# A change to a kernel

A Trainium2 kernel in raw Bass for eight cores. Each change is traced through the code before it is run; then its result is given, and at the end why.

## The inputs

From the reference program:

~~~python
kernel_name = 'mk_decoder_preln_d1_seqx_r2_6950f6'
~~~

The reference program's inputs, by name, type and shape, before any split over the cores:

~~~text
x: float32 [16, 100, 512]
ctx_1024: float32 [16, 722, 512]
L0_attn_qkv_w: float32 [1536, 512]
L0_attn_qkv_b: float32 [1536]
L0_attn_out_w: float32 [512, 512]
L0_attn_out_b: float32 [512]
L0_attn_decay_alpha: float32 [16]
L0_xattn_W_qkv: float32 [512, 1536]
L0_xattn_W_proj: float32 [512, 512]
L0_xattn_b_proj: float32 [512]
L0_ffn_router_w: float32 [16, 512]
L0_ffn_router_b: float32 [16]
L0_ffn_expert_w: float32 [16, 512, 512]
~~~

## The kernel

This version passes the check below. Parts that the changes do not touch are left out, as marked.

~~~python
from contextlib import ExitStack
import concourse.bass as bass
from concourse import mybir
F32 = mybir.dt.float32
F16 = mybir.dt.float16
ALU = mybir.AluOpType
ACT = mybir.ActivationFunctionType
AX = mybir.AxisListType
P = 128
NCORES = 8
B, T, D = 16, 100, 512
LB = B // NCORES
NTK = LB * T
S = 722
H, HD = 16, 32
E = 16
KD = D // P
HB = P // HD
NC = -(-S // P)
CS = [min(P, S - c * P) for c in range(NC)]
SH = S // 2
VW = 2 * HD + 1
NU = LB * KD
NSTEP = NU * NC
SROWS = 3 * HD
PADQ = P - T
WS = 64.0
SCALE = float(HD) ** -0.5
LN_EPS = 1e-5
EPS = 1e-10
BIG = 3.0e38
PR = 4
PV_LAG = PR - 1
NRAW = 4
ESLOTS = 7
BANKS = 8
WARM_UP = 20
IDLE_PRODUCTS = 3
PIECES = [("qkv", 0, KD), ("qkv", 1, KD), ("qkv", 2, KD), ("ctx0", 0, KD // 2), ("ctx0", 1, KD // 2), ("xqkv", 1, KD),
          ("xqkv", 2, KD), ("wo", 0, KD), ("xqkv", 0, KD), ("ctx1", 0, KD // 2), ("ctx1", 1, KD // 2), ("wp", 0, KD)]
PIECES += [("expert", e, KD) for e in range(E)]
CHUNKS = [(i, kd) for i, (_, _, n) in enumerate(PIECES) for kd in range(n)]
PIECE = {(name, k): i for i, (name, k, _) in enumerate(PIECES)}
def chunks_to(piece):
    return sum(n for _, _, n in PIECES[:piece + 1])
def chunks_of(piece):
    return range(chunks_to(piece) - PIECES[piece][2], chunks_to(piece))
NH = 7
STEPS = [(u, c) for u in range(NU) for c in range(NC)]
STD_AT, NORM_AT, TURN_AT, ROUTE_AT = (5, 2), (5, 3), (5, 4), (6, 0)
def after(step, n):
    return STEPS[STEPS.index(step) + n]
IDLE_AT = ((5, 1), (5, 2), (5, 3))
POINTS = [f"M{j}" for j in range(HB + 1)] + STEPS
DEALT = [
    ("M0", 2, [("K", 4, 0), ("K", 4, 1)]),
    ("M4", 1, [("K", 5, 0)]),
    ((0, 0), 2, [("K", 5, 1), ("V", 1, 0), ("K", 6, 0), ("K", 6, 1), ("K", 7, 0), ("K", 7, 1)]),
    ((2, 0), 3, [("V", 1, 1), ("V", 1, 2), ("V", 1, 3), ("V", 1, 4), ("V", 1, 5)]), ((4, 3), KD, [("X", 0)]),
    (TURN_AT, 1, [("T", 0)]), (ROUTE_AT, 1, [("R", 0)]), ((6, 1), 2, [("E", 0), ("E", 1), ("E", 2)]),
    ((7, 1), 1, [("G", 0), ("I", 0)]), ((7, 3), 2, [("E", 3)]),
]
FILL_AT = {}
for _point, _units in (
        ("F1", [("K", 0, 0), ("K", 0, 1)]), ("F2", [("K", 1, 0)]), ("F3", [("K", 1, 1)]), ("F4", [("V", 0, 0)]),
        ("F5", [("V", 0, 1)]), ("F6", [("V", 0, 2)]), ("F7", [("V", 0, 3)]), ("F8", [("V", 0, 4), ("K", 2, 0)]),
        ("F9", [("K", 2, 1)]), ("F10", [("K", 3, 0), ("K", 3, 1), ("V", 0, 5)])):
    FILL_AT[_point] = [(unit, 0, 1) for unit in _units]
for _first, _parts, _units in DEALT:
    _i = POINTS.index(_first)
    for _k, _unit in enumerate(_units):
        for _part in range(_parts):
            FILL_AT.setdefault(POINTS[_i + _k * _parts + _part], []).append((_unit, _part, _parts))
for _point, _units in (
        ("tail1", [("E", 4)]), ("tail2", [("X", 1)]), ("tail3", [("E", 5)]), ("tail4", [("T", 1), ("E", 6)]),
        ("tail5", [("R", 1)]), ("tail6", [("G", 1), ("I", 1)])):
    FILL_AT[_point] = [(unit, 0, 1) for unit in _units]
EVACUATE_AT = {}
for _point, _units in FILL_AT.items():
    for _unit, _part, _parts in _units:
        if _part == _parts - 1:
            _at = (POINTS + ["tail1"])[POINTS.index(_point) + 1] if _point in POINTS else _point
            EVACUATE_AT.setdefault(_at, []).append(_unit)
FILL = [unit for units in FILL_AT.values() for unit, part, _ in units if part == 0]
FILL_NO = {unit: i for i, unit in enumerate(FILL)}
TURNED = [u for u in FILL if u[0] in "KVT"]
LATER = [u for u in FILL if u[0] != "E"]
SPLIT_AT = {}
ON_POOL = {i for i, (piece, _) in enumerate(CHUNKS) if PIECES[piece][0].startswith("ctx")}
for _unit, _piece in enumerate([PIECE["wp", 0]] + [PIECE["expert", e] for e in range(NH)]):
    for _c, _chunk in zip((2, 3, 4, 5) if _unit == KD else (1, 3, 4, 5), chunks_of(_piece)):
        SPLIT_AT.setdefault((_unit, _c), []).append(_chunk)
HALF_BANKS = (2, 3, 4, 5, 6, 7, 2)
FULL = list(range(NH, E))
EBANKS = (0, 4, 6, 2)
def decoder_layer(nc, x_in, ctx_in, qkv_w, out_w, xqkv_w, xproj_w, router_w, expert_w, qk_bias, row_bias, decay,
                  ident_in, dist_in, ones_in, y_out):
    gate_dram = nc.dram_tensor("gate_scratch", [LB, E, T], F32, kind="Internal").ap()
    with ExitStack() as stack:
        base = -(-nc.sbuf_base // 64) * 64
        room = nc.sbuf_usable_end - base - 128
        stack.enter_context(nc.sbuf_tensor("slab", [P, room], mybir.dt.uint8))
        cursor = [base]
        def at(name, shape, dt):
            n = mybir.dt.size(dt)
            for s in shape[1:]:
                n *= s
            t = nc.alloc_sbuf_tensor_at(name, shape, dt, offset=cursor[0])
            cursor[0] += -(-n // 32) * 32
            assert cursor[0] <= base + room, (name, cursor[0] - base - room)
            return t
        def pair(name, shape):
            return at(name + "_hi", shape, F16), at(name + "_lo", shape, F16)
        def ring(name, n, shape, dt):
            return [at(f"{name}{i}", shape, dt) for i in range(n)]
        def sem(name):
            return stack.enter_context(nc.semaphore(name))
# ... lines 118 to 123 left out
        X = at("X", [T, LB, D], F32)
        xn = ring("xn", LB, [T, D], F32)
        x2e = xn
        nT_hi, nT_lo = pair("nT", [P, KD, NTK])
        attT_hi, attT_lo = pair("attT", [P, KD, NTK])
        qx_hi, qx_lo = pair("qx", [P, KD, NTK])
        router_raw = at("router_raw", [P, KD, E], F32)
        rT_hi, rT_lo = pair("rT", [P, KD, E])
# ... lines 132 to 146 left out
        raw = ring("raw", NRAW, [P, KD * D], F32)
        wop_hi, wop_lo = pair("wop", [P, KD, D])
        ew = [None] * ESLOTS
        first = cursor[0]
# ... lines 151 to 154 left out
        ctx_hi[1], ctx_lo[1] = pair("ctx1", [P, KD, S])
        gateB = at("gateB", [P, E, NTK], F32)
        assert cursor[0] <= end
        cursor[0] = first
# ... lines 159 to 180 left out
        cursor[0] = first
        acc = at("acc", [P, KD, NTK], F32)
        tmp = ring("tmp", 2, [P, KD, NTK], F32)
        assert cursor[0] <= end
        cursor[0] = end
# ... lines 186 to 188 left out
        KS = ring("KS", 2, [SROWS + 1, HB, 2, S], F16)
        QS = at("QS", [SROWS + 1, HB, KD, NTK], F16)
# ... lines 191 to 198 left out
        kbd = at("kbd", [P, KD, LB, HB, T], F32)
        qT = at("qT", [P, KD, NTK], F32)
        probs = ring("probs", LB, [T, KD, HB * T], F32)
        pT = ring("pT", LB, [T, KD, HB * T], F32)
# ... lines 203 to 207 left out
        psum = stack.enter_context(nc.psum_tensor("psum", [P, BANKS, 512], F32))
# ... lines 209 to 219 left out
            def __init__(self, n):
                self.bn, self.var, self.log, self.rec, self.shift, self.xn, self.tr, self.hi, self.lo, self.bias = (
                    sem(f"ln{n}_{s}") for s in ("bn", "var", "log", "rec", "shift", "xn", "tr", "hi", "lo", "bias"))
# ... lines 223 to 234 left out
        nrm, att_rd, at_tr, at_hi, at_lo = sem("nrm"), sem("att_rd"), sem("at_tr"), sem("at_hi"), sem("at_lo")
# ... lines 236 to 239 left out
        STACK_DMAS = 3
        TOP_STEPS = 16
        def need(eng, s, v):
            if v > 0:
                eng.wait_ge(s, v)
        def filled(eng, unit):
            if unit[0] == "E":
                eng.wait_ge(plain_ev, unit[1] + 1)
            else:
                eng.wait_ge(fill_free, LATER.index(unit) + 1)
        def is_split(eng, piece, kd=None):
            kd = PIECES[piece][2] - 1 if kd is None else kd
            chunks = range(chunks_to(piece - 1) + kd + 1)
            mine = [c for c in chunks if CHUNKS[c][0] == piece]
            if any(c in ON_POOL for c in mine):
                eng.wait_ge(split_lo_pool, sum(c in ON_POOL for c in chunks))
            if any(c not in ON_POOL for c in mine):
                eng.wait_ge(split_lo, sum(c not in ON_POOL for c in chunks))
        def expert_read(eng, e):
            if e < NH:
                eng.wait_ge(half_mm, e + 1)
            else:
                eng.wait_ge(e_mm, e - NH + 1)
        def add_no(e, b=None):
            return b * NH + e if e < NH else (LB - 1) * NH + e
        def normalisation(eng, st, b):
            if st is ln1 and b == 1:
                eng.wait_ge(ln1_xn1, 1)
            else:
                eng.wait_ge(st.xn, b + 1)
        def keys_stacked(eng):
            for p in (NU // 2 - 2, NU // 2 - 1):
                eng.wait_ge(ks_ld[p], 16 * STACK_DMAS)
        def raw_of(piece):
            n = PIECES[piece][2]
            w = S if n < KD else D
            return raw[piece % NRAW][:, 0:n * w].rearrange("p (k n) -> p k n", k=n)
        def split_of(piece):
            name, k, n = PIECES[piece]
            if name == "qkv":
                return wqkv_hi[:, k], wqkv_lo[:, k]
            if name == "xqkv":
                return wx[k][0][:], wx[k][1][:]
            if name == "expert":
                return ew[k % ESLOTS][0][:], ew[k % ESLOTS][1][:]
            if name in ("wo", "wp"):
                return wop_hi[:], wop_lo[:]
            b = int(name[-1])
            return ctx_hi[b][:, k * n:(k + 1) * n, :], ctx_lo[b][:, k * n:(k + 1) * n, :]
        def split_place_free(eng, piece):
# ... lines 290 to 302 left out
            elif name == "expert":
                last = {1: [("K", KD - 1, 1), ("V", 0, NC - 1)], 2: [("K", NU - 1, 1)], 4: [("V", LB - 1, NC - 1)],
                        5: [("K", NU - 1, 1), ("V", LB - 1, NC - 1)]}[k]
                eng.wait_ge(fill_mm, max(FILL_NO[unit] for unit in last) + 1)
        def first_of_engine(chunk):
            return not any((c in ON_POOL) == (chunk in ON_POOL) for c in chunks_of(CHUNKS[chunk][0]) if c < chunk)
        def weight_scale(piece):
            return 1.0 if PIECES[piece][0].startswith("ctx") else WS
        def split3(hi_a, lo_a, hi_b, lo_b):
            return ((hi_a, hi_b), (hi_a, lo_b), (lo_a, hi_b))
        def bank(i, n=P, cols=512):
            return psum[0:n, i, 0:cols]
        def blocks(i, n=P, k=KD, width=P):
            return psum[0:n, i, 0:k * width].rearrange("p (k w) -> p k w", w=width)
        def tokens(b):
            return slice(b * T, b * T + T)
        def fill_bank(unit):
            return FILL_NO[unit] % 2
        def score_bank(m, f2):
            return (4, 6, 2, 4)[m] + f2
        def turn_bank(m, f2):
            return (6, 2, 4, 6)[m] + f2
        ATTEND_BANK, OUT_BANK, LN2_BANK, Q_BANKS, WARM_UP_BANK = 2, 4, 6, (2, 3, 4, 5), 7
        def max_bank(h):
            return (2, 4, 6, 2)[h] if h < HB else 2
# ... lines 328 to 330 left out
            def load(piece):
                if piece >= NRAW:
                    is_split(sp, piece - NRAW)
                name, k, n = PIECES[piece]
                src = {"qkv": qkv_w, "xqkv": xqkv_w, "expert": expert_w, "wo": out_w, "wp": xproj_w,
                       "ctx0": ctx_in[0], "ctx1": ctx_in[1]}[name]
                src = src[k] if name in ("qkv", "xqkv", "expert") else src
                if name.startswith("ctx"):
                    src = src[:, k * n:(k + 1) * n, :]
                sp.dma_start(raw_of(piece), src).then_inc(raw_ld[piece % NRAW], 16)
# ... lines 341 to 354 left out
            def stack_queries():
                for r, part in enumerate((qx_hi, qx_lo, qx_hi)):
                    sp.dma_start(QS[HD * r:HD * r + HD, :, :, :], part[:]).then_inc(qs_ld, 16)
            def stack_keys(p):
                filled(sp, ("K", 2 * p + 1, 1))
                if p >= 2:
                    sp.wait_ge(st_mm, (2 * p - 2) * NC)
                two = slice(2 * p % 4, 2 * p % 4 + 2)
                for r, part in enumerate((k_hi, k_hi, k_lo)):
                    sp.dma_start(KS[p % 2][HD * r:HD * r + HD, :, :, :], part[:, two, :]).then_inc(ks_ld[p], 16)
# ... lines 365 to 374 left out
            def load_next():
                if nxt[0] < len(PIECES):
                    load(nxt[0])
                    nxt[0] += 1
            def send_gates(b):
                filled(sp, ("G", b))
                sp.dma_start(gate_dram[b], gateT[b][:]).then_inc(gate_out, 16)
                sp.wait_ge(gate_out, 16 * (b + 1))
                for part in range(2):
                    es = slice(part * NH, NH if part == 0 else E)
                    sp.dma_start(gateB[:, es, tokens(b)],
                                 gate_dram[b][es, :].partition_broadcast(P)).then_inc(gate_ld[b][part], 16)
# ... lines 387 to 411 left out
            def add_bias(st, b, bias):
                normalisation(pool, st, b)
                pool.tensor_tensor(X[:, b, :], X[:, b, :], bias, ALU.add).then_inc(st.bias, 1)
            def scale_probs(m):
                b, hf = m // 2, m % 2
                pool.wait_ge(s1_rec, m + 1)
                heads = slice(hf * H // 2, (hf + 1) * H // 2)
                pr = probs[b][:].rearrange("q f (j k) -> q (f j) k", j=HB)[:, heads, :]
                pool.tensor_tensor(pr, pr, sm_sum[b][:, heads].unsqueeze(2).to_broadcast([T, H // 2, T]),
                                   ALU.mult).then_inc(s1_nrm, 1)
            def split(chunk):
                piece, kd = CHUNKS[chunk]
                if chunk not in ON_POOL:
                    return
                if first_of_engine(chunk):
                    split_place_free(pool, piece)
                pool.wait_ge(split_hi, chunk + 1)
                hi, lo = split_of(piece)
                pool.tensor_tensor(lo[:, kd, :], raw_of(piece)[:, kd, :], hi[:, kd, :],
                                   ALU.subtract).then_inc(split_lo_pool, 1)
# ... lines 432 to 451 left out
            def add_parts(u):
                pool.wait_ge(nrm, 3 * u + 3)
                need(pool, at_tr, u - 1)
                pool.tensor_tensor(att2[u % 2][:], av_hi[:], av_lo[:], ALU.add).then_inc(att_rd, 1)
# ... lines 456 to 467 left out
            def add_expert(i, cols):
                need(pool, e_add, i)
                a = acc[:, :, cols]
                t = tmp[i % 2][:, :, 0:cols.stop - cols.start]
                pool.tensor_tensor(a, a, t, ALU.add).then_inc(e_add, 1)
# ... lines 473 to 490 left out
        def _(act):
            def split(chunk):
                piece, kd = CHUNKS[chunk]
                if chunk == 0:
                    act.wait_ge(first_ld, 16)
                elif kd == 0 or chunk == KD // 2:
                    act.wait_ge(raw_ld[piece % NRAW], 16 * (piece // NRAW + 1))
                if kd == 0:
                    split_place_free(act, piece)
                last = act.activation(split_of(piece)[0][:, kd, :], raw_of(piece)[:, kd, :], ACT.Copy,
                                      scale=weight_scale(piece))
                last.then_inc(split_hi, 1)
            def split_piece(name, k=0):
                for chunk in chunks_of(PIECE[name, k]):
                    split(chunk)
            def inverse_std(st, b):
                act.wait_ge(st.var, b + 1)
                act.activation(log_var[:, b:b + 1], mv[:, b, 1:2], ACT.Ln, bias=eps_col[0:T, 0:1]).then_inc(st.log, 1)
                act.wait_ge(st.log, b + 1)
                act.activation(rstd[:, b:b + 1], log_var[:, b:b + 1], ACT.Exp, scale=-0.5).then_inc(st.rec, 1)
            def normalised(st, b):
                act.wait_ge(st.shift, b + 1)
                act.activation(xn[b][:], X[:, b, :], ACT.Identity, bias=shift[:, b:b + 1],
                               scale=rstd[:, b:b + 1]).then_inc(st.xn, 1)
            def turned_hi(st, b, bk):
                act.wait_ge(st.tr, b + 1)
                act.activation(nT_hi[:, :, tokens(b)], blocks(bk, width=T), ACT.Copy).then_inc(st.hi, 1)
            act.preload_act_table_set("natural_log_exp_and_others")
            act.wait_ge(eps_set, 1)
# ... lines 520 to 533 left out
            def qk_out(i):
                act.wait_ge(qk_mm, i + 1)
                src = psum[:, 4 + i % 4, 0:NTK]
                if i < KD:
                    act.activation(qT[:, i, :], src, ACT.Identity, bias=qkb_col[:, i:i + 1],
                                   scale=1.0 / WS).then_inc(qk_ev, 1)
                    return
                for j in range(HB // 2):
                    r = slice(HD * j, HD * j + HD)
                    last = act.activation(kbd[r, i - KD, :, j, :], src[r, :].rearrange("p (b t) -> p b t", b=LB),
                                          ACT.Identity, bias=qkb_col[r, i:i + 1], scale=1.0 / WS)
                last.then_inc(k_ev, 1)
# ... lines 546 to 558 left out
            def exponentials(m):
                b, hf = m // 2, m % 2
                act.wait_ge(s1_max, m + 1)
                for h in range(hf * H // 2, (hf + 1) * H // 2):
                    pr = probs[b][:, h // HB, (h % HB) * T:(h % HB + 1) * T]
                    last = act.activation(pr, pr, ACT.Exp, bias=sm_max[b][:, h:h + 1], accum_out=sm_sum[b][:, h:h + 1])
                last.then_inc(s1_exp, 1)
            def turned_probs(m):
                b, hf = m // 2, m % 2
                for f2 in range(2):
                    act.wait_ge(pT_tr, 2 * m + f2 + 1)
                    act.activation(pT[b][:, 2 * hf + f2, :], bank(turn_bank(m, f2), T, HB * T),
                                   ACT.Copy).then_inc(pT_ev, 1)
            def attended_hi(b):
                act.wait_ge(o1_mm, b + 1)
                act.activation(attT_hi[:, :, tokens(b)], blocks(ATTEND_BANK + b, width=T), ACT.Copy).then_inc(o1_hi, 1)
            def evacuate(point):
                for unit in EVACUATE_AT.get(point, []):
# ... lines 577 to 598 left out
                    else:
                        act.activation(nT_hi[:, :, tokens(unit[1])], blocks(bk, width=T), ACT.Copy).then_inc(fill_hi, 1)
            split_piece("xqkv", 1)
            exponentials(0)
# ... lines 603 to 631 left out
            for f in range(KD):
                act.wait_ge(q_mm, f + 1)
                act.activation(qx_hi[:, f, :], bank(Q_BANKS[f], P, NTK), ACT.Copy, scale=1.0 / WS).then_inc(q_hi, 1)
            evacuate("F10")
            act.wait_ge(ident_ld, 16)
            act.activation(ident16[:], ident[0:T, 0:T], ACT.Copy).then_inc(ident_set, 1)
            def max_out(u):
                b, f = u // KD, u % KD
                act.wait_ge(max_tr, u + 1)
                act.activation(QS[SROWS:SROWS + 1, :, f, tokens(b)],
                               psum[SROWS:SROWS + 1, 2, 0:HB * T].rearrange("o (j t) -> o j t", j=HB),
                               ACT.Copy).then_inc(max_ev, 1)
            def attended_again_hi(u):
                b, f = u // KD, u % KD
                act.wait_ge(at_tr, u + 1)
                act.activation(attT_hi[:, f, tokens(b)], psum[:, 6 + u % 2, 300:300 + T], ACT.Copy).then_inc(at_hi, 1)
            def gate_exp(b):
                act.wait_ge(top_dve, b * TOP_STEPS + 2)
                act.activation(ex[:, b, :], ex[:, b, :], ACT.Exp).then_inc(lg_exp, 1)
# ... lines 651 to 653 left out
            for n in range(NSTEP):
# ... lines 655 to 660 left out
                act.activation(P_hi[r][0:m, 0:HB * T], bank(4 + n % 2, m, HB * T), ACT.Exp, scale=SCALE)
                act.activation(P32[r][0:m, :], bank(4 + n % 2, m, HB * T), ACT.Exp, scale=SCALE).then_inc(p_exp, 1)
                evacuate((u, c))
                if c == 5 and u > 0:
# ... lines 665 to 683 left out
        def _(dve):
            def split(chunk):
                piece, kd = CHUNKS[chunk]
                if chunk in ON_POOL:
                    return
                if first_of_engine(chunk):
                    split_place_free(dve, piece)
                dve.wait_ge(split_hi, chunk + 1)
                hi, lo = split_of(piece)
                dve.scalar_tensor_tensor(out=lo[:, kd, :], in0=raw_of(piece)[:, kd, :], scalar=weight_scale(piece),
                                         in1=hi[:, kd, :], op0=ALU.mult, op1=ALU.subtract).then_inc(split_lo, 1)
            def split_piece(name, k=0):
                for chunk in chunks_of(PIECE[name, k]):
                    split(chunk)
            def statistics(st, b):
                dve.bn_stats(stats[:, b, :], X[:, b, :]).then_inc(st.bn, 1)
                dve.wait_ge(st.bn, b + 1)
                dve.bn_aggr(mv[:, b, :], stats[:, b, :]).then_inc(st.var, 1)
            def scale_shift(st, b):
                dve.wait_ge(st.rec, b + 1)
                dve.scalar_tensor_tensor(out=shift[:, b:b + 1], in0=mv[:, b, 0:1], scalar=-1.0, in1=rstd[:, b:b + 1],
                                         op0=ALU.mult, op1=ALU.mult).then_inc(st.shift, 1)
            def turned_lo(st, b, bk):
                dve.wait_ge(st.hi, b + 1)
                dve.scalar_tensor_tensor(out=nT_lo[:, :, tokens(b)], in0=blocks(bk, width=T), scalar=1.0,
                                         in1=nT_hi[:, :, tokens(b)], op0=ALU.mult, op1=ALU.subtract).then_inc(st.lo, 1)
            dve.memset(qx_hi[:], 0.0).then_inc(zeros_set, 1)
            dve.wait_ge(x_ld, 16)
# ... lines 712 to 735 left out
            def keys_out(i):
                dve.wait_ge(qk_mm, i + 1)
                for j in range(HB // 2, HB):
                    r = slice(HD * j, HD * j + HD)
                    last = dve.tensor_scalar(kbd[r, i - KD, :, j, :],
                                             psum[r, 4 + i % 4, 0:NTK].rearrange("p (b t) -> p b t", b=LB), 1.0 / WS,
                                             qkb_col[r, i:i + 1], ALU.mult, ALU.add)
                last.then_inc(k_ev2, 1)
            def v_out(b):
                dve.wait_ge(v_mm, b + 1)
                dve.scalar_tensor_tensor(out=V1[b][:], in0=bank(b, T), scalar=1.0 / WS, in1=vb_row, op0=ALU.mult,
                                         op1=ALU.add).then_inc(v_ev, 1)
            dve.wait_ge(rows_ld, 16)
            def half(hf):
                return slice(hf * H // 2, (hf + 1) * H // 2)
            def by_head(b):
                return probs[b][:].rearrange("q f (j k) -> q (f j) k", j=HB)
            def logits(m):
                b, hf = m // 2, m % 2
                dve.wait_ge(s1_mm, m + 1)
                f, bk = slice(2 * hf, 2 * hf + 2), score_bank(m, 0)
                dve.scalar_tensor_tensor(out=probs[b][:, f, :], in0=psum[0:T, bk:bk + 2, 0:HB * T], scalar=SCALE,
                                         in1=decay_bias[:, f, :], op0=ALU.mult, op1=ALU.add).then_inc(s1_t, 1)
                dve.wait_ge(s1_t, m + 1)
                dve.tensor_reduce(sm_max[b][:, half(hf)], by_head(b)[:, half(hf), :], AX.X, ALU.max,
                                  negate=True).then_inc(s1_max, 1)
            def invert_sums(m):
                b, hf = m // 2, m % 2
                dve.wait_ge(s1_exp, m + 1)
                dve.reciprocal(sm_sum[b][:, half(hf)], sm_sum[b][:, half(hf)]).then_inc(s1_rec, 1)
            def attended_lo(b):
                dve.wait_ge(o1_hi, b + 1)
                dve.scalar_tensor_tensor(out=attT_lo[:, :, tokens(b)], in0=blocks(ATTEND_BANK + b, width=T), scalar=1.0,
                                         in1=attT_hi[:, :, tokens(b)], op0=ALU.mult, op1=ALU.subtract).then_inc(o1_lo, 1)
            def residual(b, src, bias, done):
                dve.wait_ge(bias, b + 1)
                dve.scalar_tensor_tensor(out=X[:, b, :], in0=src, scalar=1.0 / WS, in1=X[:, b, :], op0=ALU.mult,
                                         op1=ALU.add).then_inc(done, 1)
                dve.wait_ge(done, b + 1)
# ... lines 775 to 787 left out
            def evacuate(point):
                for unit in EVACUATE_AT.get(point, []):
# ... lines 790 to 796 left out
                    if kind == "K":
# ... lines 798 to 800 left out
                        cols = slice(SH * hf, SH * hf + SH)
                        last = dve.scalar_tensor_tensor(out=k_lo[:, u % 4, cols], in0=bank(bk, P, SH), scalar=1.0 / WS,
                                                        in1=k_hi[:, u % 4, cols], op0=ALU.mult, op1=ALU.subtract)
                    elif kind == "V":
# ... lines 805 to 809 left out
                    elif kind == "T":
                        cols = tokens(unit[1])
                        last = dve.scalar_tensor_tensor(out=nT_lo[:, :, cols], in0=blocks(bk, width=T), scalar=1.0,
                                                        in1=nT_hi[:, :, cols], op0=ALU.mult, op1=ALU.subtract)
                    elif kind == "X":
                        b = unit[1]
                        dve.wait_ge(ln2.bias, b + 1)
                        last = dve.scalar_tensor_tensor(out=X[:, b, :], in0=bank(bk, T), scalar=1.0 / WS,
                                                        in1=X[:, b, :], op0=ALU.mult, op1=ALU.add)
                    elif kind == "R":
                        b = unit[1]
                        last = dve.scalar_tensor_tensor(out=lg[:, b, 0:E], in0=bank(bk, T, E), scalar=1.0 / WS,
                                                        in1=rb_row, op0=ALU.mult, op1=ALU.add)
                    elif kind == "G":
                        last = dve.tensor_copy(gateT[unit[1]][:], bank(bk, E, T))
                    else:
                        keys_stacked(dve)
                        last = dve.tensor_copy(acc[:, :, tokens(unit[1])], blocks(bk, width=T))
                    last.then_inc(fill_free, 1)
                    if kind == "X":
                        filled(dve, unit)
                        statistics(ln3, unit[1])
            keys_out(4)
# ... lines 833 to 861 left out
            dve.wait_ge(out_mm, 1)
            residual(0, bank(OUT_BANK, T), ln1.bias, res1)
            statistics(ln2, 0)
            evacuate("F6")
            attended_lo(1)
            evacuate("F7")
            dve.wait_ge(out_mm, 2)
            residual(1, bank(OUT_BANK + 1, T), ln1.bias, res1)
            statistics(ln2, 1)
            for b in range(LB):
# ... lines 872 to 876 left out
            for f in range(KD):
                dve.wait_ge(q_hi, f + 1)
                dve.scalar_tensor_tensor(out=qx_lo[:, f, :], in0=bank(Q_BANKS[f], P, NTK), scalar=1.0 / WS,
                                         in1=qx_hi[:, f, :], op0=ALU.mult, op1=ALU.subtract).then_inc(q_lo, 1)
            evacuate("F10")
            def maximum(h):
                dve.wait_ge(max_mm, h + 1)
                bk = max_bank(h)
                dve.tensor_reduce(negm[:, h:h + 1], psum[0:T, bk:bk + 2, 0:SH], AX.XY, ALU.max,
                                  negate=True).then_inc(max_rd, 1)
            def normalise(u):
                pv = psum[0:T, 6 + u % 2, 0:HB * VW].rearrange("q (j w) -> q j w", w=VW)
                dve.wait_ge(pv_mm, (u + 1) * NC)
                need(dve, att_rd, u)
                dve.reciprocal(rden[:].unsqueeze(2), pv[:, :, HD:HD + 1]).then_inc(nrm, 1)
                dve.wait_ge(nrm, 3 * u + 1)
                scale = rden[:].unsqueeze(2).to_broadcast([T, HB, HD])
                dve.tensor_tensor(av_hi[:], pv[:, :, 0:HD], scale, ALU.mult).then_inc(nrm, 1)
                dve.tensor_tensor(av_lo[:], pv[:, :, HD + 1:VW], scale, ALU.mult).then_inc(nrm, 1)
            def attended_again_lo(u):
                b, f = u // KD, u % KD
                dve.wait_ge(at_hi, u + 1)
                dve.scalar_tensor_tensor(out=attT_lo[:, f, tokens(b)], in0=psum[:, 6 + u % 2, 300:300 + T], scalar=1.0,
                                         in1=attT_hi[:, f, tokens(b)], op0=ALU.mult, op1=ALU.subtract).then_inc(at_lo, 1)
            chained = [0]
            def chain(ins):
                chained[0] += 1
                ins.then_inc(top_dve, 1)
                dve.wait_ge(top_dve, chained[0])
            def share(b, i):
                return gsum[:, b, i:i + 1].to_broadcast([T, E])
            def largest_logits(b):
                lg_b = lg[:, b, 0:E]
                filled(dve, ("R", b))
                chain(dve.max(top8[:, b, :], lg[:, b, :]))
                chain(dve.tensor_tensor(ex[:, b, :], lg_b, top8[:, b, 2:3].to_broadcast([T, E]), ALU.subtract))
                chain(dve.match_replace(rep[:, b, :], top8[:, b, :], lg[:, b, :], -BIG))
                chain(dve.tensor_tensor(mask[:, b, :], rep[:, b, 0:E], lg_b, ALU.not_equal))
            def router_softmax(b):
                ex_b = ex[:, b, :]
                dve.wait_ge(lg_exp, b + 1)
                chain(dve.tensor_reduce(gsum[:, b, 0:1], ex_b, AX.X, ALU.add))
                chain(dve.reciprocal(gsum[:, b, 1:2], gsum[:, b, 0:1]))
                chain(dve.tensor_tensor(ex_b, ex_b, share(b, 1), ALU.mult))
                chain(dve.tensor_tensor(ex_b, ex_b, mask[:, b, :], ALU.mult))
                chain(dve.tensor_reduce(gsum[:, b, 2:3], ex_b, AX.X, ALU.add))
            def gates(b):
                ex_b = ex[:, b, :]
                chain(dve.tensor_scalar(gsum[:, b, 2:3], gsum[:, b, 2:3], EPS, None, ALU.add))
                chain(dve.reciprocal(gsum[:, b, 3:4], gsum[:, b, 2:3]))
                chain(dve.tensor_tensor(ex_b, ex_b, share(b, 3), ALU.mult))
                chain(dve.tensor_reduce(gsum[:, b, 4:5], ex_b, AX.X, ALU.add))
                chain(dve.tensor_scalar(gsum[:, b, 5:6], gsum[:, b, 4:5], EPS, WS, ALU.max, ALU.mult))
                chain(dve.reciprocal(gsum[:, b, 6:7], gsum[:, b, 5:6]))
                chain(dve.tensor_tensor(gate[:, b, :], ex_b, share(b, 6), ALU.mult))
            def residual_with_router(b):
                dve.tensor_scalar(gsum[:, b, 5:6], gsum[:, b, 4:5], EPS, None, ALU.mult).then_inc(x2e_set, 1)
                dve.wait_ge(x2e_set, 2 * b + 1)
                dve.tensor_scalar(x2e[b][:], X[:, b, :], gsum[:, b, 5:6], None, ALU.add).then_inc(x2e_set, 1)
# ... lines 936 to 964 left out
            scale_shift(ln3, 1)
            evacuate("tail4")
            evacuate("tail5")
            largest_logits(1)
            router_softmax(1)
            gates(1)
            residual_with_router(1)
            evacuate("tail6")
            for e in range(NH, NH + 3):
                split_piece("expert", e)
# ... lines 975 to 979 left out
            for e in FULL:
# ... lines 981 to 983 left out
                if e < E - 1:
                    dve.wait_ge(e_mm, e - NH + 1)
                    src = psum[:, bk:bk + 2, 0:2 * NTK].rearrange("p k (f t) -> p k f t", f=2)
                    multiply(add_no(e), e, src, slice(0, NTK)).then_inc(e_mul, 1)
            for half in range(2):
                dve.wait_ge(e_mm, len(FULL) + half)
                g = gateB[:, E - 1, :].unsqueeze(1).to_broadcast([P, 2, NTK])
                ks = slice(2 * half, 2 * half + 2)
                i = add_no(E - 1)
                need(dve, e_add, i - 1)
                t = tmp[i % 2][:, ks, :]
                src = psum[:, EBANKS[(len(FULL) - 1) % 4] + half, 0:2 * NTK].rearrange("p (f t) -> p f t", f=2)
                dve.tensor_tensor(t, src, g, ALU.mult).then_inc(e_mul, 1)
                dve.wait_ge(e_mul, len(FULL) + half)
                dve.wait_ge(e_add, i)
                dve.tensor_tensor(acc[:, ks, :], acc[:, ks, :], t, ALU.add).then_inc(e_add, 1)
        @block.tensor
        def _(pe):
            def product(dst, stationary, moving, arrive=None, part=0, parts=1):
                n = 0
                for kd in range(KD):
                    if arrive is not None and n * parts // (3 * KD) == part:
                        arrive(kd)
                    for a, b in split3(*stationary(kd), *moving(kd)):
                        if n * parts // (3 * KD) == part:
                            mm = pe.matmul(dst, a, b, start=(n == 0), stop=(n == 3 * KD - 1), skip_group_check=parts > 1)
                        n += 1
                return mm
            def transposes(dst, src):
                for kd in range(KD):
                    last = pe.transpose(dst[:, kd, 0:T], src[0:T, kd * P:kd * P + P], ident[0:T, 0:T])
                return last
            def turn_tokens(st, b, bk):
                normalisation(pe, st, b)
                transposes(blocks(bk, width=T), xn[b]).then_inc(st.tr, 1)
            def arriving(name, k=0):
                return lambda kd: is_split(pe, PIECE[name, k], kd)
            def keep_warm(bk, operand, n):
                for _ in range(n):
                    pe.matmul(bank(bk, P, 2 * NTK), operand[:, 0, 0:P], operand[:, 0:2, :], start=True, stop=True)
            pe.wait_ge(zeros_set, 1)
            keep_warm(WARM_UP_BANK, qx_hi, WARM_UP)
            pe.wait_ge(ident_ld, 16)
            for b in range(LB):
                turn_tokens(ln1, b, 2 + b)
            pe.wait_ge(ln1.lo, LB)
            for i in range(2 * KD):
                need(pe, qk_ev, min(i - 3, KD))
                w, f = i // KD, slice(i % KD * P, i % KD * P + P)
                product(psum[:, 4 + i % 4, 0:NTK], lambda kd: (wqkv_hi[:, w, kd, f], wqkv_lo[:, w, kd, f]),
                        lambda kd: (nT_hi[:, kd, :], nT_lo[:, kd, :]),
                        arriving("qkv", w) if i % KD == 0 else None).then_inc(qk_mm, 1)
            def values(b):
                product(bank(b, T), lambda kd: (nT_hi[:, kd, tokens(b)], nT_lo[:, kd, tokens(b)]),
                        lambda kd: (wqkv_hi[:, 2, kd, :], wqkv_lo[:, 2, kd, :]),
                        arriving("qkv", 2) if b == 0 else None).then_inc(v_mm, 1)
            def scores(m):
                b, hf = m // 2, m % 2
                for f2 in range(2):
                    f = 2 * hf + f2
                    mm = pe.matmul(bank(score_bank(m, f2), T, HB * T), qT[:, f, tokens(b)],
                                   kbd[:, f, b, :, :].rearrange("p j t -> p (j t)"), start=True, stop=True)
                mm.then_inc(s1_mm, 1)
            def turn_probs(m):
                b, hf = m // 2, m % 2
                pe.wait_ge(s1_nrm, m + 1)
                pe.wait_ge(s1_t, min(m + 2, 4))
                need(pe, pT_ev, 2 if m == 3 else 0)
                for f2 in range(2):
                    for j in range(HB):
                        tr = pe.transpose(psum[0:T, turn_bank(m, f2), j * T:j * T + T],
                                          probs[b][:, 2 * hf + f2, j * T:j * T + T], ident[0:T, 0:T])
                    tr.then_inc(pT_tr, 1)
            def attend(b):
                pe.wait_ge(pT_ev, 4 * b + 4)
                pe.wait_ge(v_ev, b + 1)
                for f in range(KD):
                    for j in range(HB):
                        h = f * HB + j
                        mm = pe.matmul(psum[HD * j:HD * j + HD, ATTEND_BANK + b, f * T:f * T + T],
                                       V1[b][:, h * HD:h * HD + HD], pT[b][:, f, j * T:j * T + T], start=True, stop=True)
                mm.then_inc(o1_mm, 1)
            def project_out(b):
                pe.wait_ge(o1_lo, b + 1)
                pe.wait_ge(pT_ev, 6)
                product(bank(OUT_BANK + b, T), lambda kd: (attT_hi[:, kd, tokens(b)], attT_lo[:, kd, tokens(b)]),
                        lambda kd: (wop_hi[:, kd, :], wop_lo[:, kd, :]),
                        arriving("wo") if b == 0 else None).then_inc(out_mm, 1)
            def expert(e, dst, cols, half_done=None, part=0, parts=1):
                hi, lo = ew[e % ESLOTS]
                mm = None
                for nb in range(KD):
                    if nb * parts // KD != part:
                        continue
                    n = slice(nb * P, nb * P + P)
                    mm = product(dst(nb), lambda kd: (hi[:, kd, n], lo[:, kd, n]),
                                 lambda kd: (nT_hi[:, kd, cols], nT_lo[:, kd, cols]))
                    if half_done is not None and nb == KD // 2 - 1:
                        mm.then_inc(half_done, 1)
                return mm
            def fill(point):
                for unit, part, parts in FILL_AT.get(point, []):
                    i, bk, kind = FILL_NO[unit], fill_bank(unit), unit[0]
                    if i >= 2:
                        filled(pe, FILL[i - 2])
                    if kind == "K":
                        _, u, hf = unit
                        b, f = u // KD, slice(u % KD * P, u % KD * P + P)
                        cols = slice(SH * hf, SH * hf + SH)
                        is_split(pe, PIECE[f"ctx{b}", 1])
                        is_split(pe, PIECE["xqkv", 1])
                        mm = product(bank(bk, P, SH), lambda kd: (wx[1][0][:, kd, f], wx[1][1][:, kd, f]),
                                     lambda kd: (ctx_hi[b][:, kd, cols], ctx_lo[b][:, kd, cols]), None, part, parts)
                    elif kind == "V":
                        _, b, c = unit
                        cols = slice(c * P, c * P + CS[c])
                        is_split(pe, PIECE[f"ctx{b}", 1])
                        is_split(pe, PIECE["xqkv", 2])
                        mm = product(bank(bk, CS[c]), lambda kd: (ctx_hi[b][:, kd, cols], ctx_lo[b][:, kd, cols]),
                                     lambda kd: (wx[2][0][:, kd, :], wx[2][1][:, kd, :]), None, part, parts)
                    elif kind == "X":
                        b = unit[1]
                        is_split(pe, PIECE["wp", 0])
                        mm = product(bank(bk, T), lambda kd: (attT_hi[:, kd, tokens(b)], attT_lo[:, kd, tokens(b)]),
                                     lambda kd: (wop_hi[:, kd, :], wop_lo[:, kd, :]),
                                     lambda kd: pe.wait_ge(at_lo, b * KD + kd + 1), part, parts)
                    elif kind == "T":
                        pe.wait_ge(ln3.xn, unit[1] + 1)
                        mm = transposes(blocks(bk, width=T), xn[unit[1]])
                    elif kind == "R":
                        b = unit[1]
                        filled(pe, ("T", b))
                        pe.wait_ge(router_split, 2)
                        mm = product(bank(bk, T, E), lambda kd: (nT_hi[:, kd, tokens(b)], nT_lo[:, kd, tokens(b)]),
                                     lambda kd: (rT_hi[:, kd, :], rT_lo[:, kd, :]))
                    elif kind == "G":
                        b = unit[1]
                        pe.wait_ge(top_dve, (b + 1) * TOP_STEPS)
                        mm = pe.transpose(bank(bk, E, T), gate[:, b, :], ident[0:T, 0:T])
                    elif kind == "I":
                        pe.wait_ge(x2e_set, 2 * unit[1] + 2)
                        mm = transposes(blocks(bk, width=T), x2e[unit[1]])
                    else:
                        e = unit[1]
                        filled(pe, ("T", 0))
                        is_split(pe, PIECE["expert", e])
                        mm = expert(e, lambda nb: psum[:, bk, nb * T:nb * T + T], tokens(0), None, part, parts)
                    if part == parts - 1:
                        mm.then_inc(fill_mm, 1)
# ... lines 1133 to 1166 left out
            for f in range(KD):
                w = slice(f * P, f * P + P)
                product(bank(Q_BANKS[f], P, NTK), lambda kd: (wx[0][0][:, kd, w], wx[0][1][:, kd, w]),
                        lambda kd: (nT_hi[:, kd, :], nT_lo[:, kd, :]),
                        arriving("xqkv", 0) if f == 0 else None).then_inc(q_mm, 1)
            fill("F10")
            def scores_for_max(h):
                u = h // HB
                b, f, j = u // KD, u % KD, h % HB
                if j == 0:
                    pe.wait_ge(ks_ld[u // 2], 16 * STACK_DMAS)
                need(pe, max_rd, h if h >= HB else h - HB + 2)
                need(pe, max_ev, u)
                for i in range(2):
                    mm = pe.matmul(bank(max_bank(h) + i, T, SH), QS[0:SROWS, j, f, tokens(b)],
                                   KS[u // 2 % 2][0:SROWS, j, u % 2, SH * i:SH * i + SH], start=True, stop=True)
                mm.then_inc(max_mm, 1)
            def turn_max(u):
                if u == 0:
                    pe.wait_ge(ident_set, 1)
                pe.wait_ge(max_rd, (u + 1) * HB)
                for j in range(HB):
                    mm = pe.matmul(psum[SROWS:SROWS + 1, 2, j * T:j * T + T], negm[:, u * HB + j:u * HB + j + 1],
                                   ident16[:], start=True, stop=True)
                mm.then_inc(max_tr, 1)
            def weighted_values(n):
                u, c = n // NC, n % NC
                b, f = u // KD, u % KD
                m, r = CS[c], n % PR
                if n == 0:
                    pe.wait_ge(pad_set, 2 + 2 * PR)
                if f == 0:
                    filled(pe, ("V", b, c))
                if c == 0:
                    need(pe, at_lo, u - 1)
                pe.wait_ge(p_los, n + 1)
                for j in range(HB):
                    h, o, q = f * HB + j, j * VW, slice(j * T, j * T + P)
                    pe.matmul(psum[:, 6 + u % 2, o:o + VW], P_hi[r][0:m, q], VA[b][0:m, c, h, :],
                              start=(c == 0 and j == 0), stop=False, skip_group_check=True)
                    mm = pe.matmul(psum[:, 6 + u % 2, o:o + HD + 1], P_lo[r][0:m, q], VA[b][0:m, c, h, 0:HD + 1],
                                   start=False, stop=(c == NC - 1), skip_group_check=True)
                mm.then_inc(pv_mm, 1)
            def turn_attended(u):
                pe.wait_ge(att_rd, u + 1)
                pe.transpose(psum[:, 6 + u % 2, 300:300 + T], att2[u % 2][:].rearrange("q j d -> q (j d)"),
                             ident[0:T, 0:T]).then_inc(at_tr, 1)
            pe.wait_ge(qs_ld, 16 * STACK_DMAS)
            for j in range(HB):
                scores_for_max(j)
                fill(f"M{j}")
            turn_max(0)
            fill("M4")
            pe.wait_ge(ones_ld, 32)
            for n in range(NSTEP):
                u, c = n // NC, n % NC
                b, f, m = u // KD, u % KD, CS[c]
                if c == 0:
                    pe.wait_ge(max_ev, u + 1)
                need(pe, p_exp, n - 1)
                for j in range(HB):
                    mm = pe.matmul(psum[0:m, 4 + n % 2, j * T:j * T + T],
                                   KS[u // 2 % 2][:, j, u % 2, c * P:c * P + m], QS[:, j, f, tokens(b)],
                                   start=True, stop=True)
                mm.then_inc(st_mm, 1)
                if c < HB and u + 1 < NU:
                    scores_for_max((u + 1) * HB + c)
                if c == 5 and u > 0:
                    turn_attended(u - 1)
                if n >= PV_LAG:
                    weighted_values(n - PV_LAG)
                fill((u, c))
                if (u, c) in IDLE_AT:
                    filled(pe, FILL[FILL_NO["T", 0] - 2])
                    keep_warm(fill_bank(("T", 0)), nT_hi, IDLE_PRODUCTS)
                if c == HB - 1 and u + 1 < NU:
                    turn_max(u + 1)
            for n in range(NSTEP - PV_LAG, NSTEP):
                weighted_values(n)
            fill("tail1")
            turn_attended(NU - 1)
            for i in range(2, 6):
                fill(f"tail{i}")
            pe.wait_ge(at_lo, NU)
            for e in range(NH):
                if e == 2:
                    fill("tail6")
                bk = HALF_BANKS[e]
                if bk in HALF_BANKS[:e]:
                    pe.wait_ge(half_mul, HALF_BANKS.index(bk) + 1)
                is_split(pe, PIECE["expert", e])
                expert(e, lambda nb: psum[:, bk, nb * T:nb * T + T], tokens(1)).then_inc(half_mm, 1)
            for i, e in enumerate(FULL):
                bk = EBANKS[i % 4]
                if i >= 4:
                    pe.wait_ge(e_mul, i - 3)
                elif bk == 0:
                    pe.wait_ge(fill_free, len(LATER))
                    pe.wait_ge(plain_ev, NH)
                else:
                    pe.wait_ge(half_mul, max(k + 1 for k, bank in enumerate(HALF_BANKS) if bank in (bk, bk + 1)))
                is_split(pe, PIECE["expert", e])
                expert(e, lambda nb: psum[:, bk + nb // 2, nb % 2 * NTK:nb % 2 * NTK + NTK], slice(0, NTK),
                       e_mm if e == E - 1 else None).then_inc(e_mm, 1)
def kernel(x, ctx_1024, L0_attn_qkv_w, L0_attn_qkv_b, L0_attn_out_w, L0_attn_out_b, L0_attn_decay_alpha,
           L0_xattn_W_qkv, L0_xattn_W_proj, L0_xattn_b_proj, L0_ffn_router_w, L0_ffn_router_b, L0_ffn_expert_w):
    import numpy as np
    import concourse.bacc as bacc
    from concourse.bass_utils import run_bass_kernel_spmd
    def whole(a):
        return np.ascontiguousarray(np.asarray(a))
    def by_rows(w, parts=1):
        w = np.asarray(w).reshape(KD, P, parts, -1).transpose(2, 1, 0, 3)
        return whole(w if parts > 1 else w[0])
    def repeated(a, n):
        return np.broadcast_to(np.asarray(a), (n,) + np.asarray(a).shape)
    def heads_inside(w):
        return np.asarray(w).reshape(D, KD, HB, HD).transpose(0, 1, 3, 2).reshape(D, D)
    qkv_b = np.asarray(L0_attn_qkv_b)
    xq, xk, xv = np.split(np.asarray(L0_xattn_W_qkv), 3, axis=1)
    tokens = np.arange(T, dtype=np.float32)
    shared = {
        "qkv_w": by_rows(np.asarray(L0_attn_qkv_w).T, 3),
        "out_w": by_rows(np.asarray(L0_attn_out_w).T),
        "xqkv_w": by_rows(np.concatenate([heads_inside(xq), heads_inside(xk), xv], axis=1), 3),
        "xproj_w": by_rows(L0_xattn_W_proj),
# ... lines 1293 to 1306 left out
    a = {n: nc.dram_tensor(n, v.shape, mybir.dt.from_np(v.dtype), kind="ExternalInput").ap() for n, v in maps[0].items()}
    y = nc.dram_tensor("y", (P, KD, NTK), F32, kind="ExternalOutput").ap()
# ... lines 1309 to 1314 left out
~~~

## The check

Each version is built for the chip and then run in the instruction-level simulator with its race detector on. The run must end, and the outputs must be finite and agree with the reference within bounds. A version can fail by a data race, a semaphore race, a deadlock, NaN or inf, wrong values, a read of memory that it has not written, or a refusal by the build. The simulator fills memory that was never written with NaN and refuses most reads of bytes that still belong to an earlier tile. The race detector takes semaphore waits and drains, with what follows from them, as order. Queue order serves between TensorE's matmuls and transposes, except in the row-tile case below; on another engine it does not order a compute instruction's write after an earlier compute instruction's read, whatever the distance. It also counts as data races, when nothing orders them, two engines on one PSUM bank and 32-partition quadrant, reads included; two matmuls from different row tiles of one tiling mode into one bank and quadrant; and two Pool instructions in which different Q7 cores both read or both write the same 16 partitions, the cores being counted from each operand's start partition. A wait on an engine's compute instruction covers its earlier compute instructions. Most reads of SBUF or PSUM bytes last written under another tensor's name are refused, padding included.

## Change 1, to the kernel above

~~~diff
--- before.py
+++ after.py
@@ -35,7 +35,7 @@
 ESLOTS = 7
 BANKS = 8
 WARM_UP = 20
-IDLE_PRODUCTS = 3
+IDLE_PRODUCTS = 5
 PIECES = [("qkv", 0, KD), ("qkv", 1, KD), ("qkv", 2, KD), ("ctx0", 0, KD // 2), ("ctx0", 1, KD // 2), ("xqkv", 1, KD),
           ("xqkv", 2, KD), ("wo", 0, KD), ("xqkv", 0, KD), ("ctx1", 0, KD // 2), ("ctx1", 1, KD // 2), ("wp", 0, KD)]
 PIECES += [("expert", e, KD) for e in range(E)]
@@ -50,7 +50,8 @@
 STD_AT, NORM_AT, TURN_AT, ROUTE_AT = (5, 2), (5, 3), (5, 4), (6, 0)
 def after(step, n):
     return STEPS[STEPS.index(step) + n]
-IDLE_AT = ((5, 1), (5, 2), (5, 3))
+IDLE_AT = {(5, 1): ("T", 0), (5, 2): ("T", 0), (5, 3): ("T", 0), (5, 5): ("R", 0)}
+IDLE_TAIL = {"tail4": (("T", 1), 10), "tail6": (("G", 1), 8)}
 POINTS = [f"M{j}" for j in range(HB + 1)] + STEPS
 DEALT = [
     ("M0", 2, [("K", 4, 0), ("K", 4, 1)]),
@@ -1020,7 +1021,7 @@
                 return lambda kd: is_split(pe, PIECE[name, k], kd)
             def keep_warm(bk, operand, n):
                 for _ in range(n):
-                    pe.matmul(bank(bk, P, 2 * NTK), operand[:, 0, 0:P], operand[:, 0:2, :], start=True, stop=True)
+                    pe.matmul(bank(bk, P, 2 * NTK), operand[:, 0, 0:P], operand[:, 0:2, 0:NTK], start=True, stop=True)
             pe.wait_ge(zeros_set, 1)
             keep_warm(WARM_UP_BANK, qx_hi, WARM_UP)
             pe.wait_ge(ident_ld, 16)
@@ -1211,6 +1212,9 @@
                 pe.wait_ge(att_rd, u + 1)
                 pe.transpose(psum[:, 6 + u % 2, 300:300 + T], att2[u % 2][:].rearrange("q j d -> q (j d)"),
                              ident[0:T, 0:T]).then_inc(at_tr, 1)
+            def warm_until(unit, n):
+                filled(pe, FILL[FILL_NO[unit] - 2])
+                keep_warm(fill_bank(unit), wop_hi, n)
             pe.wait_ge(qs_ld, 16 * STACK_DMAS)
             for j in range(HB):
                 scores_for_max(j)
@@ -1237,8 +1241,7 @@
                     weighted_values(n - PV_LAG)
                 fill((u, c))
                 if (u, c) in IDLE_AT:
-                    filled(pe, FILL[FILL_NO["T", 0] - 2])
-                    keep_warm(fill_bank(("T", 0)), nT_hi, IDLE_PRODUCTS)
+                    warm_until(IDLE_AT[u, c], IDLE_PRODUCTS)
                 if c == HB - 1 and u + 1 < NU:
                     turn_max(u + 1)
             for n in range(NSTEP - PV_LAG, NSTEP):
@@ -1246,10 +1249,13 @@
             fill("tail1")
             turn_attended(NU - 1)
             for i in range(2, 6):
+                if f"tail{i}" in IDLE_TAIL:
+                    warm_until(*IDLE_TAIL[f"tail{i}"])
                 fill(f"tail{i}")
             pe.wait_ge(at_lo, NU)
             for e in range(NH):
                 if e == 2:
+                    warm_until(*IDLE_TAIL["tail6"])
                     fill("tail6")
                 bk = HALF_BANKS[e]
                 if bk in HALF_BANKS[:e]:
~~~

### Trace

1. The diff, hunk by hunk.
 - `IDLE_PRODUCTS` goes from 3 to 5.
 - `IDLE_AT` turns from a tuple into a dict with an added entry (5,5) -> ("R",0). `IDLE_TAIL` is new, for tail4 and tail6.
 - `keep_warm` slices its moving operand `[:, 0:2, 0:NTK]`.
 - `warm_until(unit, n)` is new: a `filled` wait, then `n` matmuls into `fill_bank(unit)` that read `wop_hi`.
 - The step loop calls it in place of the two old lines, whose operand was `nT_hi`.
 - The tail loop calls it before tail4, and the `e == 2` branch before tail6.
 No semaphore, allocation or DMA is added.

2. Numbering of `FILL`, which settles the banks. The F points give 14 units, numbers 0 to 13: K00, K01, K10, K11, V00 to V04, K20, K21, K30, K31, V05. The dealt units follow: K40 14, K41 15, K50 16, K51 17, V10 18, K60 19, K61 20, K70 21, K71 22, V11 to V15 as 23 to 27, X0 28, T0 29, R0 30, E0 to E2 as 31 to 33, G0 34, I0 35, E3 36. The tails give E4 37, X1 38, E5 39, T1 40, E6 41, R1 42, G1 43, I1 44. So T0 is in bank 1, R0 in bank 0, T1 in bank 0 and G1 in bank 1.

3. Shapes. `bank(bk, P, 2 * NTK)` is 128 partitions by 400 fp32 columns, 1600 bytes, inside one 2 KiB bank. The warm-up passes `qx_hi`, `[P, KD, NTK]`, where `0:NTK` is the whole last axis, so that call is unchanged. With `wop_hi`, `[P, KD, D]`, the moving operand is 2 x 200 = 400 columns and the stationary operand is 128 x 128. Without the new slice it would have been 2 x 512. Both operands are F16 in SBUF and the output is fp32 PSUM, which is legal for TensorE.

4. Who writes `wop_hi` before the first read at (5,1)? ACT's `split` writes it for piece "wo" and then "wp". `SPLIT_AT` deals wp to unit 0 at c = 1, 3, 4, 5. PE reaches the fill of X0 at (4,3), since X0 has four parts: (4,3), (4,4), (4,5), (5,0). That fill calls `is_split(pe, PIECE["wp", 0])`, which waits on `split_lo`. DVE increments `split_lo` only after `dve.wait_ge(split_hi, chunk + 1)`, so the wait carries ACT's high half too. All 512 columns of kd 0 and 1 are then written under the name `wop_hi`.

5. Does anything write `wop_hi` after that, making the later warm reads race? `split_of` returns `wop` only for "wo" and "wp", and wp is the last of these. The lines that build `ew` are left out, but X1 reads `wop` at tail2, after experts 0 to 6 have been split in units 1 to 7. A slot lying on `wop` would already break that product, and `FULL` reuses the same seven slots. `wop` is also allocated below `first`, so `acc` and `tmp` lie beyond it. No later writer appears.

6. Trips (5,1), (5,2), (5,3). `warm_until(("T",0), 5)` waits for `FILL[27]`, V15, then writes bank 1. V15's last part is at (4,2) and it is evacuated at (4,3). This is the wait the removed lines had, so no wait is lost. T0 itself comes at (5,4), on the same queue. V15 covers 82 partitions while the warm product covers 128, so the fourth quadrant has older readers. They precede V15 in the bank's chain of `filled` waits (V13 was waited for before V15), so they are covered.

7. Trip (5,5), the new one. It waits for `FILL[28]`, X0, as `fill_free >= LATER.index(X0) + 1`, then writes bank 0. Could PE stop here on an evacuation that needs a later PE instruction? X0 ends at (5,0) and its DVE evacuation is dealt to (5,1). PE has already passed T0 at (5,4), which waits for `ln3.xn >= 1`; that chain starts from `statistics(ln3, 0)`, behind `filled(dve, unit)` for X0. The new wait is therefore already met in substance and cannot close a cycle.

8. Is there a reader or an open group in bank 0 at (5,5)? `evacuate` is partly left out, but the printed X branch reads the bank once on DVE and `fill_free` follows that read. T0's evacuation, by ACT and then DVE, is in bank 1. R0 starts at (6,0) with `start=True`, which clears the bank's bits as the Trainium skill's PSUM page states, so the warm sums cannot leak into the router logits. Scores use banks 4 and 5, maxima 2 and 3, values 6 and 7.

9. tail4. `i` runs 2 to 5 and only tail4 is in `IDLE_TAIL`. Ten products go to bank 0 after the wait for `FILL[38]`, X1. The next instruction group, T1's fill, opens with that same `filled(pe, FILL[38])`, so the wait is only moved earlier by the warm products. E5, just before, is in bank 1. T1's transposes then overwrite the columns that its evacuation reads.

10. tail6, inside the expert loop at e = 2. `FILL[41]` is E6, so `filled` waits for `plain_ev >= 7`, and eight products go to bank 1. G1's fill begins with the same wait. E6 was issued at tail4, and its evacuation does not wait on half-batch products that come later on PE, or the existing wait would stop there too. R1 and I1 are in bank 0. The half-batch products of e = 0 and 1 are in banks 2 and 3. G1 then writes E x T by transpose, and its copy reads only `bank(bk, E, T)`.

11. Does a partial product straddle a warm call? The multi-part units near the calls are X0, ended at (5,0), and E0, begun at (6,1); tail units have one part. No accumulation group is open in a bank that a warm call writes, so no `start=True` clears a needed bit.

12. Other uses of the reads dropped or names changed. `(u, c) in IDLE_AT` and `IDLE_AT[u, c]` both work on the dict, and `POINTS` does not use it. Dropping `nT_hi` removes a PE read of a buffer that T0's evacuation writes. Every new product is K = 128 with a full output, so no separate row tile shares a bank. The values are finite fp16 weights scaled by 64, and 128-term fp32 sums of them stay finite.

13. Weighing. No step leaves a fault. The riskiest new access is the warm write into bank 0 at (5,5), ahead of R0; it is closed by `filled(pe, FILL[FILL_NO[unit] - 2])`, which stands after X0's evacuation. The read of `wop_hi` is closed by `is_split(pe, PIECE["wp", 0])` in X0's fill. The forecast is that the version passes.

Verdict before the run: it passes the check (chance of passing: 93 in 100).

### Result

The version passed the check. It also gave the right result on a Trainium2 chip.

## Why change 1 passed

A near version failed with a data race:

~~~text
RaceCondition: Single-core race (core 0)
WRITE(attT_hi_58) without proper synchronization with prior op READ(attT_hi_58) which is PE instruction #1169, but this WRITE is only synchronized with PE instructions through #1156.
Prior Instruction I-3417 :  PE Matmult out=[dt.float32@psum_set:[[4096, 128], [1, 400]]] in=[dt.float16@attT_hi_58_set:[[800, 128], [1, 400]], dt.float16@attT_hi_58_set:[[800, 128], [1, 128]]] start_tensor_calc=True stop_tensor_calc=True tile_size=(128, 128) tile_position=(0, 0) 
[cut]
~~~

From that version to this one:

~~~diff
--- before.py
+++ after.py
@@ -1022,5 +1022,5 @@
             def keep_warm(bk, operand, n):
                 for _ in range(n):
-                    pe.matmul(bank(bk, P, 2 * NTK), operand[:, 0, 0:P], operand[:, 0:2, :], start=True, stop=True)
+                    pe.matmul(bank(bk, P, 2 * NTK), operand[:, 0, 0:P], operand[:, 0:2, 0:NTK], start=True, stop=True)
             pe.wait_ge(zeros_set, 1)
             keep_warm(WARM_UP_BANK, qx_hi, WARM_UP)
@@ -1215,5 +1215,5 @@
             def warm_until(unit, n):
                 filled(pe, FILL[FILL_NO[unit] - 2])
-                keep_warm(fill_bank(unit), attT_hi, n)
+                keep_warm(fill_bank(unit), wop_hi, n)
             pe.wait_ge(qs_ld, 16 * STACK_DMAS)
             for j in range(HB):
~~~

The riskiest choice is the operand of the new warm products at (5,5). At c == 5, `turn_attended(4)` goes out first, then `weighted_values`, then the warm products. ACT's `attended_again_hi(4)` waits only for `at_tr`, and then writes `attT_hi[:, f, tokens(b)]` with b = 1, f = 0.

In the near version the warm products read `attT_hi`, planes 0 and 1 over all 200 tokens. They stand after the transpose that releases the write, so the write may land during the reads.

The message fits. Its write is covered through PE #1156. If that is the transpose of `turn_attended(4)`, the eight `weighted_values` matmuls and five warm products behind it, with no fill at (5,5), end at #1169, the read it blames. The part of the message shown does not name the writer, and the call of `attended_again_hi` lies in left-out lines. The printed code leaves `attended_again_hi(4)`: the call for u = 5 waits for a later transpose, and those for u = 6 and 7 write planes 2 and 3, which no warm product reads.

Here `keep_warm(fill_bank(unit), wop_hi, n)` reads weights instead. `is_split(pe, PIECE["wp", 0])` in X0's fill precedes the first warm read, and "wp" is the last piece whose split targets `wop`. The slice `0:NTK` keeps the product at 400 columns.

The rule comes from the message: a write needs order after earlier reads by another engine. In the output banks, `filled(pe, FILL[FILL_NO[unit] - 2])` guards the previous evacuation.

The trace in hindsight. Steps 4 and 5 decided it: they asked who writes `wop_hi` before the first warm read and whether anything writes it afterwards. Step 2's numbering recounts correctly, with R0 at 30 and T1 at 40 in bank 0, T0 at 29 and G1 at 43 in bank 1. Step 5 rested on left-out `ew` lines and argued through X1's product; steps 7, 8 and 10 rested on partly left-out evacuation and normalisation lines. The pass settles for the simulator that no slot write races with the `wop_hi` reads and that the earlier waits close no cycle; the separate chip run also gave the right result.

To carry over. When filler matmuls are added or moved, check their input operands as well as their output bank: a filler placed after the PE instruction that releases another engine's write must not read the bytes of that write unless a wait orders the two.
